# A change to a kernel

A Trainium2 kernel in Tile for eight cores. Each change is traced through the code before it is run; then its result is given, and at the end why.

## The inputs

The reference program's inputs, by name, type and shape, before any split over the cores:

~~~text
L0_attn_a_x: bfloat16 [8, 512, 256]
L0_attn_a_W_q: bfloat16 [256, 256]
L0_attn_a_W_k: bfloat16 [256, 256]
L0_attn_a_W_v: bfloat16 [256, 256]
L0_attn_b_q_w: bfloat16 [16, 64, 256]
L0_attn_b_q_b: bfloat16 [16, 1, 64]
L0_attn_b_k_w: bfloat16 [16, 64, 256]
L0_attn_b_k_b: bfloat16 [16, 1, 64]
L0_attn_b_v_w: bfloat16 [16, 64, 256]
L0_attn_b_v_b: bfloat16 [16, 1, 64]
L0_attn_b_l_w: bfloat16 [256, 1024]
L0_attn_b_l_b: bfloat16 [1, 256]
L0_ffn_W_r: bfloat16 [256, 256]
L0_ffn_W_k: bfloat16 [256, 256]
L0_ffn_W_v: bfloat16 [256, 256]
L0_ffn_mu_r: bfloat16 [256]
L0_ffn_mu_k: bfloat16 [256]
~~~

## The kernel

This version passes the check below.

~~~python
from concourse import bass, mybir
from concourse.masks import make_identity
from concourse.replica_groups import get_dma_mask_from_physical, logical_to_physical_core_id
BF = mybir.dt.bfloat16
F32 = mybir.dt.float32
AF = mybir.ActivationFunctionType
OP = mybir.AluOpType
AX = mybir.AxisListType
ET = mybir.EngineType
CORES = ("core_a", "core_b", "hbm")
def input_shard_spec():
    return {"L0_attn_a_x": (CORES, None, None)}
def kernel(tc, ins, outs):
    nc = tc.nc
    out = outs[0]
    x_in = ins["L0_attn_a_x"]
    with tc.sbuf_pool(name="const", bufs=1) as cst, tc.sbuf_pool(name="rot", bufs=3) as rot, \
            tc.psum_pool(name="ps", bufs=1) as ps, tc.sbuf_pool(name="attn", bufs=2) as at, \
            tc.manual_schedule(engines={ET.PE, ET.Activation, ET.DVE, ET.Pool}):
        def bank(shape, dtype, name):
            return ps.tile(shape, dtype, name=name, tag="s", bufs=4)
        def bank2(shape, dtype, name):
            return ps.tile(shape, dtype, name=name, tag="pp", bufs=2)
        x_sb = cst.tile([128, 4, 256], BF, name="x_sb")
        xr = x_in[0].rearrange("(t p) d -> p t d", p=128)
        nc.sync.dma_start(out=x_sb[:, 0:2, :], in_=xr[:, 0:2, :])
        nc.scalar.dma_start(out=x_sb[:, 2:4, :], in_=xr[:, 2:4, :])
        nat = {}
        def load_nat(key, eng):
            t = cst.tile([128, 2, 256], BF, name="nat_" + key)
            eng.dma_start(out=t[:], in_=ins["L0_attn_a_W_" + key].rearrange("(c p) d -> p c d", p=128))
            nat[key] = t
        load_nat("k", nc.sync)
        load_nat("v", nc.scalar)
        load_nat("q", nc.sync)
        small = cst.tile([20, 128], BF, name="small")
        nc.sync.dma_start(out=small[16:18, :], in_=ins["L0_ffn_mu_r"].rearrange("(c p) -> c p", p=128))
        nc.sync.dma_start(out=small[18:20, :], in_=ins["L0_ffn_mu_k"].rearrange("(c p) -> c p", p=128))
        nc.sync.dma_start(out=small[0:8, :], in_=ins["L0_attn_b_q_b"].rearrange("(c h) o p -> c (h o p)", h=2))
        nc.sync.dma_start(out=small[8:16, :], in_=ins["L0_attn_b_k_b"].rearrange("(c h) o p -> c (h o p)", h=2))
        raw = {}
        for key in ("k", "r", "v"):
            raw[key] = cst.tile([128, 2, 256], BF, name="raw_" + key)
            for dc in range(2):
                nc.sync.dma_start(out=raw[key][:, dc, :], in_=ins["L0_ffn_W_" + key][:, dc * 128 : dc * 128 + 128], transpose=True)
        WB = {k: cst.tile([128, 2, 1024], BF, name="wb_" + k) for k in ("q", "k", "v")}
        for w in ("q", "k", "v"):
            for dc in range(2):
                src = ins["L0_attn_b_%s_w" % w].rearrange("h p d -> (h p) d")
                nc.sync.dma_start(out=WB[w][:, dc, :], in_=src[:, dc * 128 : dc * 128 + 128], transpose=True)
        vb_bc = cst.tile([128, 1024], BF, name="vb_bc")
        lb_bc = cst.tile([128, 256], BF, name="lb_bc")
        nc.sync.dma_start(out=lb_bc[:], in_=ins["L0_attn_b_l_b"].rearrange("o n -> (o n)").partition_broadcast(128))
        nc.sync.dma_start(out=vb_bc[:], in_=ins["L0_attn_b_v_b"].rearrange("h o p -> (o h p)").partition_broadcast(128))
        LWT = cst.tile([128, 8, 256], BF, name="lwt")
        for c in range(8):
            nc.sync.dma_start(out=LWT[:, c, :], in_=ins["L0_attn_b_l_w"][:, c * 128 : c * 128 + 128], transpose=True)
        warm = cst.tile([128, 1], F32, name="warm")
        nhalf = cst.tile([128, 8], F32, name="nhalf")
        nc.vector.memset(nhalf[:], -0.5)
        nc.scalar.activation(out=warm[:], in_=nhalf[:, 0:1], func=AF.Exp)
        ident = cst.tile([128, 128], BF, name="ident")
        make_identity(nc, ident[:])
        ones_c = cst.tile([128, 128], BF, name="ones_c")
        nc.gpsimd.memset(ones_c[:], 1.0 / 512.0)
        every = cst.tile([128, 8, 4, 256], BF, name="every")
        x4 = cst.tile([128, 4, 256], BF, name="x4")
        WT = {k: cst.tile([128, 2, 256], BF, name="wt_" + k) for k in ("q", "k", "v", "fk", "fr", "fv", "fk2", "fr2")}
        smallT = cst.tile([128, 20], F32, name="smallT")
        omu = cst.tile([128, 4], F32, name="omu")
        xT2 = cst.tile([128, 2, 513], BF, name="xT2")
        xT4 = cst.tile([128, 2, 513], BF, name="xT4")
        nc.gpsimd.memset(xT2[:, :, 0:1], 0.0)
        nc.gpsimd.memset(xT4[:, :, 0:1], 0.0)
        class LN:
            def __init__(self, src, xT, off, h, tag):
                self.src, self.xT, self.off, self.h, self.tag = src, xT, off, h, "%s%d" % (tag, h)
                self.st = cst.tile([128, 2, 6], F32, name="st" + self.tag)
                self.mv = cst.tile([128, 2, 2], F32, name="mv" + self.tag)
                self.rs = cst.tile([128, 2], F32, name="rs" + self.tag)
                self.ve = cst.tile([128, 2], F32, name="ve" + self.tag)
                self.xn = cst.tile([128, 2, 256], BF, name="xn" + self.tag)
            def stats(self, i):
                nc.vector.bn_stats(out=self.st[:, i, :], in_=self.src[:, 2 * self.h + i, :])
                nc.vector.bn_aggr(out=self.mv[:, i, :], in_=self.st[:, i, :])
            def pow(self):
                nc.vector.tensor_scalar(out=self.ve[:], in0=self.mv[:, :, 1], scalar1=1e-5, scalar2=None, op0=OP.add)
                nc.gpsimd.tensor_tensor(out=self.rs[:], in0=self.ve[:], in1=nhalf[:, 0:2], op=OP.pow)
            def norm(self):
                for i in range(2):
                    nc.vector.tensor_scalar(
                        out=self.xn[:, i, :], in0=self.src[:, 2 * self.h + i, :], scalar1=self.mv[:, i, 0:1], scalar2=self.rs[:, i : i + 1],
                        op0=OP.subtract, op1=OP.mult,
                    )
            def tr(self):
                self.pt = bank([128, 2, 256], BF, "pt" + self.tag)
                for i in range(2):
                    for dc in range(2):
                        nc.tensor.transpose(self.pt[:, dc, i * 128 : i * 128 + 128], self.xn[:, i, dc * 128 : dc * 128 + 128], ident[:])
            def evac(self, eng):
                o = self.xT[:, :, self.off + self.h * 256 : self.off + self.h * 256 + 256]
                if eng == "v":
                    nc.vector.tensor_copy(out=o, in_=self.pt[:])
                else:
                    nc.scalar.copy(out=o, in_=self.pt[:])
        xT1 = cst.tile([128, 2, 512], BF, name="xT1")
        a0, a1 = LN(x_sb, xT1, 0, 0, "1"), LN(x_sb, xT1, 0, 1, "1")
        for a in (a0, a1):
            a.stats(0)
            a.stats(1)
            a.pow()
        a0.norm()
        a1.norm()
        for n, key in enumerate(("k", "v", "q")):
            pt = (bank, bank2, bank2)[n]([128, 2, 256], BF, "ptw")
            for ec in range(2):
                for dc in range(2):
                    nc.tensor.transpose(pt[:, dc, ec * 128 : ec * 128 + 128], nat[key][:, ec, dc * 128 : dc * 128 + 128], ident[:])
            nc.scalar.copy(out=WT[key][:], in_=pt[:])
        a0.tr()
        a0.evac("s")
        a1.tr()
        a1.evac("v")
        ss = cst.tile([128, 4, 2], F32, name="ss")
        ssc = cst.tile([128, 4, 2], F32, name="ssc")
        rn = cst.tile([128, 4, 2], F32, name="rn")
        qs = cst.tile([128, 4, 256], BF, name="qs")
        kv = cst.tile([128, 4, 256], BF, name="kv")
        pg = ps.tile([128, 2, 512], F32, name="pg", tag="acc")
        PKV, PQ = {}, {}
        def a_mm(t):
            PKV[t] = pkv = bank([128, 512], F32, "pkv")
            PQ[t] = pq = bank2([128, 256], F32, "pq")
            for j, key in ((0, "k"), (1, "q"), (2, "v")):
                for dc in range(2):
                    o = pq[:] if key == "q" else pkv[:, j * 128 : j * 128 + 256]
                    nc.tensor.matmul(o, lhsT=xT1[:, dc, t * 128 : t * 128 + 128], rhs=WT[key][:, dc, :], start=dc == 0 and key != "v", stop=dc == 1, skip_group_check=True)
        def a_norm(t):
            for j, p in ((0, PKV[t][:, 0:256]), (1, PQ[t][:])):
                junk = rot.tile([128, 256], BF, name="junk")
                nc.scalar.activation(out=junk[:], in_=p, func=AF.Square, accum_out=ss[:, t, j : j + 1])
            nc.vector.tensor_scalar(out=ssc[:, t, :], in0=ss[:, t, :], scalar1=1e-24, scalar2=None, op0=OP.max)
            nc.gpsimd.tensor_tensor(out=rn[:, t, :], in0=ssc[:, t, :], in1=nhalf[:, 0:2], op=OP.pow)
        def a_fin(t):
            nc.scalar.copy(out=vsb[:, t, :], in_=PKV[t][:, 256:512])
            nc.vector.scalar_tensor_tensor(out=kv[:, t, :], in0=PKV[t][:, 0:256], scalar=rn[:, t, 0:1], in1=vsb[:, t, :], op0=OP.mult, op1=OP.mult)
            nc.vector.tensor_scalar(out=qs[:, t, :], in0=PQ[t][:], scalar1=rn[:, t, 1:2], scalar2=None, op0=OP.mult)
            nc.tensor.matmul(pg[:, 0, 0:256], lhsT=ones_c[:], rhs=kv[:, t, :], start=t == 0, stop=t == 3)
        vsb = cst.tile([128, 4, 256], BF, name="vsb")
        def fscale(eng, key, dc):
            mu = 2 if key[0] == "k" else 0
            sc = omu[:, mu + dc : mu + dc + 1] if len(key) == 2 else smallT[:, 16 + mu + dc : 17 + mu + dc]
            o, i = WT["f" + key][:, dc, :], raw[key[0]][:, dc, :]
            if eng == "s":
                nc.scalar.activation(out=o, in_=i, func=AF.Copy, scale=sc)
            else:
                eng.tensor_scalar(out=o, in0=i, scalar1=sc, scalar2=None, op0=OP.mult)
        a_mm(0)
        pts = bank([128, 20], BF, "pts")
        nc.tensor.transpose(pts[:], small[:], ident[0:20, 0:20])
        a_mm(1)
        a_norm(0)
        nc.scalar.copy(out=smallT[:], in_=pts[:])
        a_norm(1)
        a_fin(0)
        a_mm(2)
        a_norm(2)
        nc.vector.tensor_scalar(out=omu[:], in0=smallT[:, 16:20], scalar1=-1.0, scalar2=1.0, op0=OP.mult, op1=OP.add)
        a_fin(1)
        a_mm(3)
        a_norm(3)
        a_fin(2)
        a_fin(3)
        for key in ("k", "k2"):
            for dc in range(2):
                fscale("s", key, dc)
        gf = cst.tile([128, 256], BF, name="gf")
        nc.scalar.copy(out=gf[:], in_=pg[:, 0, 0:256])
        x1 = cst.tile([128, 4, 256], BF, name="x1")
        b0, b1 = LN(x1, xT2, 1, 0, "2"), LN(x1, xT2, 1, 1, "2")
        def mk_x1(t, eng):
            tmp = rot.tile([128, 256], BF, name="qg")
            eng.tensor_tensor(out=tmp[:], in0=qs[:, t, :], in1=gf[:], op=OP.mult)
            eng.tensor_tensor(out=x1[:, t, :], in0=tmp[:], in1=x_sb[:, t, :], op=OP.add)
        mk_x1(2, nc.gpsimd)
        mk_x1(0, nc.vector)
        b0.stats(0)
        mk_x1(1, nc.vector)
        b0.stats(1)
        b0.pow()
        mk_x1(3, nc.vector)
        b1.stats(1)
        b1.stats(0)
        b1.pow()
        b0.norm()
        b1.norm()
        for key in ("r", "r2"):
            for dc in range(2):
                fscale("s", key, dc)
        b0.tr()
        b0.evac("s")
        nc.scalar.mul(out=WT["fv"][:], in_=raw["v"][:], mul=0.5)
        b1.tr()
        b1.evac("s")
        class FFN:
            def __init__(self, src, dst, xT, h, tag):
                self.src, self.dst, self.xT, self.h, self.tag = src, dst, xT, h, "%s%d" % (tag, h)
                self.kact = cst.tile([128, 2, 256], BF, name="kact" + self.tag)
                self.rl = cst.tile([128, 2, 256], BF, name="rl" + self.tag)
                self.th = cst.tile([128, 2, 256], BF, name="th" + self.tag)
                self.y = cst.tile([128, 2, 256], BF, name="y" + self.tag)
            def k(self):
                h = self.h
                pk = bank([128, 2, 256], F32, "pk" + self.tag)
                for e in range(2):
                    n = 0
                    for w, off in (("fk", 1), ("fk2", 0)):
                        for dc in range(2):
                            nc.tensor.matmul(pk[:, e, :], lhsT=WT[w][:, dc, e * 128 : e * 128 + 128], rhs=self.xT[:, dc, off + h * 256 : off + h * 256 + 256], start=n == 0 and e == 0, stop=n == 3, skip_group_check=True)
                            n += 1
                    nc.scalar.activation(out=self.rl[:, e, :], in_=pk[:, e, :], func=AF.Relu)
                    nc.vector.tensor_tensor(out=self.kact[:, e, :], in0=self.rl[:, e, :], in1=self.rl[:, e, :], op=OP.mult)
            def r(self):
                pr = bank([128, 2, 256], F32, "pr" + self.tag)
                for i in range(2):
                    t = 2 * self.h + i
                    n = 0
                    for w, off in (("fr", 1), ("fr2", 0)):
                        for dc in range(2):
                            nc.tensor.matmul(pr[:, i, :], lhsT=self.xT[:, dc, off + t * 128 : off + t * 128 + 128], rhs=WT[w][:, dc, :], start=n == 0 and i == 0, stop=n == 3, skip_group_check=True)
                            n += 1
                nc.scalar.activation(out=self.th[:], in_=pr[:], func=AF.Tanh, scale=0.5)
            def o(self):
                self.po = bank2([128, 2, 256], F32, "po" + self.tag)
                for i in range(2):
                    for e in range(2):
                        nc.tensor.matmul(self.po[:, i, :], lhsT=self.kact[:, e, i * 128 : i * 128 + 128], rhs=WT["fv"][:, e, :], start=e == 0 and i == 0, stop=e == 1, skip_group_check=True)
            def fin(self, i):
                t = 2 * self.h + i
                nc.vector.scalar_tensor_tensor(out=self.y[:, i, :], in0=self.th[:, i, :], scalar=1.0, in1=self.po[:, i, :], op0=OP.add, op1=OP.mult)
                nc.vector.tensor_tensor(out=self.dst[:, t, :], in0=self.y[:, i, :], in1=self.src[:, t, :], op=OP.add)
        x2 = cst.tile([128, 4, 256], BF, name="x2")
        f0, f1 = FFN(x1, x2, xT2, 0, "2"), FFN(x1, x2, xT2, 1, "2")
        xT3 = cst.tile([128, 2, 512], BF, name="xT3")
        c0, c1 = LN(x2, xT3, 0, 0, "3"), LN(x2, xT3, 0, 1, "3")
        f0.k()
        f0.r()
        f1.k()
        f0.o()
        f1.r()
        for i in range(2):
            f0.fin(i)
            c0.stats(i)
        c0.pow()
        f1.o()
        for i in range(2):
            f1.fin(i)
            c1.stats(i)
        c1.pow()
        c0.norm()
        c1.norm()
        c0.tr()
        c0.evac("s")
        c1.tr()
        c1.evac("s")
        x3 = cst.tile([128, 4, 256], BF, name="x3")
        vv = cst.tile([128, 8, 4, 128], BF, name="vv")
        x2b = cst.tile([128, 4, 256], BF, name="x2b")
        lsum = cst.tile([128, 8, 4, 2], F32, name="lsum")
        rinv = cst.tile([128, 8, 4, 2], F32, name="rinv")
        acc_t = ps.tile([128, 2, 512], F32, name="acc", tag="acc")
        acc = acc_t[:].rearrange("p b (i d) -> p (b i) d", i=2)
        QT, KT, E, VS, PC, CT, PV = {}, {}, {}, {}, {}, {}, {}
        def proj(hp, w):
            pp = bank2([128, 512], F32, "pp" + w)
            for dc in range(2):
                nc.tensor.matmul(pp[:], lhsT=WB[w][:, dc, hp * 128 : hp * 128 + 128], rhs=xT3[:, dc, :], start=dc == 0, stop=dc == 1)
            d = at.tile([128, 512], BF, name=w + "T")
            b = hp + (8 if w == "k" else 0)
            if w == "k" and hp == 0:
                nc.scalar.activation(out=d[:], in_=pp[:], func=AF.Identity, bias=smallT[:, b : b + 1])
            else:
                nc.vector.tensor_scalar(out=d[:], in0=pp[:], scalar1=smallT[:, b : b + 1], scalar2=None, op0=OP.add)
            (QT if w == "q" else KT)[hp] = d
        def vproj(hp):
            pp = bank2([128, 4, 128], F32, "ppv")
            for t in range(4):
                for dc in range(2):
                    nc.tensor.matmul(pp[:, t, :], lhsT=xT3[:, dc, t * 128 : t * 128 + 128], rhs=WB["v"][:, dc, hp * 128 : hp * 128 + 128], start=dc == 0 and t == 0, stop=dc == 1, skip_group_check=True)
            nc.vector.tensor_tensor(
                out=vv[:, hp], in0=pp[:], in1=vb_bc[:, hp * 128 : hp * 128 + 128].unsqueeze(1).to_broadcast([128, 4, 128]), op=OP.add)
        S = {}
        def scores(g):
            hp, kb = divmod(g, 4)
            for h in range(2):
                s = bank([128, 512], F32, "sc")
                r = slice(h * 64, h * 64 + 64)
                nc.tensor.matmul(s[:], lhsT=KT[hp][r, kb * 128 : kb * 128 + 128], rhs=QT[hp][r, :], start=True, stop=True)
                S[g, h] = s
        def exps(g):
            hp, kb = divmod(g, 4)
            if kb == 0:
                E[hp] = [at.tile([128, 4, 512], BF, name="E%d" % h, bufs=3) for h in range(2)]
                VS[hp] = at.tile([128, 4, 128], BF, name="vs")
            for h in range(2):
                nc.scalar.activation(out=E[hp][h][:, kb, :], in_=S.pop((g, h))[:], func=AF.Exp, scale=0.125, accum_out=lsum[:, hp, kb, h : h + 1])
        def vscale(hp, kbs):
            k0, k1 = kbs
            nc.vector.reciprocal(out=rinv[:, hp, k0:k1, :], in_=lsum[:, hp, k0:k1, :])
            for kb in range(k0, k1):
                nc.gpsimd.tensor_tensor(
                    out=VS[hp][:, kb, :].rearrange("p (h c) -> p h c", h=2),
                    in0=vv[:, hp, kb, :].rearrange("p (h c) -> p h c", h=2),
                    in1=rinv[:, hp, kb, :].unsqueeze(2).to_broadcast([128, 2, 64]),
                    op=OP.mult,
                )
        def av(hp, kbs):
            if kbs[0] == 0:
                PC[hp] = bank2([128, 512], F32, "pc")
            for kb in range(*kbs):
                for h in range(2):
                    nc.tensor.matmul(PC[hp][h * 64 : h * 64 + 64, :], lhsT=VS[hp][:, kb, h * 64 : h * 64 + 64], rhs=E[hp][h][:, kb, :], start=kb == 0, stop=kb == 3)
        def ctx_evac(hp, split=False):
            CT[hp] = at.tile([128, 512], BF, name="cT")
            if split:
                nc.vector.tensor_copy(out=CT[hp][:, 0:256], in_=PC[hp][:, 0:256])
                nc.scalar.copy(out=CT[hp][:, 256:512], in_=PC[hp][:, 256:512])
            else:
                nc.vector.tensor_copy(out=CT[hp][:], in_=PC[hp][:])
        def outp(hp, ts):
            for t in range(*ts):
                nc.tensor.matmul(acc[:, t, :], lhsT=CT[hp][:, t * 128 : t * 128 + 128], rhs=LWT[:, hp, :], start=(hp == 0 and t % 2 == 0), stop=hp == 7, skip_group_check=True)
        proj(0, "q")
        proj(0, "k")
        for t in range(4):
            nc.gpsimd.tensor_tensor(out=x2b[:, t, :], in0=x2[:, t, :], in1=lb_bc[:], op=OP.add)
        scores(0)
        for g in range(32):
            hp, kb = divmod(g, 4)
            if kb == 3 and hp < 7:
                nc.gpsimd.memset(every[:, hp + 1], 0.0)
            if g < 31 and kb < 3:
                scores(g + 1)
            exps(g)
            if hp < 7:
                if kb == 0:
                    if hp >= 1:
                        vscale(hp - 1, (0, 4))
                    proj(hp + 1, "q")
                elif kb == 1:
                    proj(hp + 1, "k")
                    if hp >= 2:
                        outp(hp - 2, (0, 2))
                elif kb == 2:
                    vproj(hp)
                    if hp >= 2:
                        outp(hp - 2, (2, 4))
                else:
                    scores(g + 1)
                    if hp >= 1:
                        av(hp - 1, (0, 4))
                        ctx_evac(hp - 1)
            else:
                if kb == 0:
                    vscale(6, (0, 4))
                    vproj(7)
                    outp(5, (0, 4))
                elif kb == 1:
                    av(6, (0, 4))
                    ctx_evac(6)
                    vscale(7, (0, 1))
                elif kb == 2:
                    vscale(7, (1, 2))
                    outp(6, (0, 4))
                    av(7, (0, 1))
                else:
                    vscale(7, (2, 3))
                    av(7, (1, 2))
        vscale(7, (3, 4))
        av(7, (2, 4))
        ctx_evac(7, True)
        outp(7, (0, 4))
        d0, d1 = LN(x3, xT4, 1, 0, "4"), LN(x3, xT4, 1, 1, "4")
        g0, g1 = FFN(x3, x4, xT4, 0, "4"), FFN(x3, x4, xT4, 1, "4")
        for d in (d0, d1):
            for i in range(2):
                t = 2 * d.h + i
                nc.vector.tensor_tensor(out=x3[:, t, :], in0=acc[:, t, :], in1=x2b[:, t, :], op=OP.add)
                d.stats(i)
            d.pow()
        d0.norm()
        d1.norm()
        d0.tr()
        d0.evac("s")
        d1.tr()
        d1.evac("s")
        g0.k()
        g0.r()
        g1.k()
        g0.o()
        g1.r()
        g0.fin(0)
        g0.fin(1)
        g1.o()
        g1.fin(0)
        g1.fin(1)
        pieces = ((0, 2), (2, 4))
        with tc.collective(replica_groups=[list(range(8))], shared_outs=[every[:]], sems=len(pieces)) as cc:
            for arm in tc.SwitchCoreId([ET.Pool], n=128):
                rank = arm.logical % 8
                base = arm.logical - rank
                here = arm.pa.phys
                root = logical_to_physical_core_id(base, 0)
                if rank == 0:
                    cc.wait_entry_barrier(synchronizes=[every[:]])
                    for j, (p0, p1) in enumerate(pieces):
                        total = 0
                        for r in range(1, 8):
                            total += bin(get_dma_mask_from_physical(logical_to_physical_core_id(base + r, 0), root)).count("1")
                        cc.wait_inc(cc.sems[j], total, acquire=[every[:, :, p0:p1, :]])
                else:
                    for j, (p0, p1) in enumerate(pieces):
                        cc.remote_dma(
                            every[:, rank, p0:p1, :].rearrange("p t d -> p (t d)"), x4[:, p0:p1, :].rearrange("p t d -> p (t d)"),
                            remote_sem=cc.sems[j], pid=root % 8, routing_id=arm.pa.rid,
                            dma_engine_mask=get_dma_mask_from_physical(here, root))
        for j, (p0, p1) in enumerate(pieces):
            for t in range(p0, p1):
                rows = slice(t * 128, t * 128 + 128)
                nc.sync.dma_start(out=out[0, rows, :], in_=x4[:, t, :])
                nc.sync.dma_start(out=out[1:8, rows, :].rearrange("b p d -> p b d"), in_=every[:, 1:8, t, :])
~~~

## The check

Each version is built for the chip and then run in the instruction-level simulator with its race detector on. The run must end, and the outputs must be finite and agree with the reference within bounds. A version can fail by a data race, a semaphore race, a deadlock, NaN or inf, wrong values, a read of memory that it has not written, or a refusal by the build. The simulator fills memory that was never written with NaN and refuses most reads of bytes that still belong to an earlier tile. Tile gives a tile its slot at its first write; tiles of one tag take their slots in the order in which the code first writes them, while other ready work may be reordered; a deadlock over slots is found when the kernel is built.

## Change 1, to the kernel above

~~~diff
--- before.py
+++ after.py
@@ -59,8 +59,16 @@
         nhalf = cst.tile([128, 8], F32, name="nhalf")
         nc.vector.memset(nhalf[:], -0.5)
         nc.scalar.activation(out=warm[:], in_=nhalf[:, 0:1], func=AF.Exp)
+        zeros = cst.tile([128, 512], BF, name="zeros")
+        nc.vector.memset(zeros[:], 0.0)
         ident = cst.tile([128, 128], BF, name="ident")
         make_identity(nc, ident[:])
+        acc_t = ps.tile([128, 2, 512], F32, name="acc", tag="acc")
+        acc = acc_t[:].rearrange("p b (i d) -> p (b i) d", i=2)
+        def keep_warm(n):
+            for _ in range(n):
+                nc.tensor.matmul(acc_t[:, 1, :], lhsT=zeros[:, 0:128], rhs=zeros[:], start=True, stop=True, skip_group_check=True)
+        keep_warm(6)
         ones_c = cst.tile([128, 128], BF, name="ones_c")
         nc.gpsimd.memset(ones_c[:], 1.0 / 512.0)
         every = cst.tile([128, 8, 4, 256], BF, name="every")
@@ -80,10 +88,11 @@
                 self.rs = cst.tile([128, 2], F32, name="rs" + self.tag)
                 self.ve = cst.tile([128, 2], F32, name="ve" + self.tag)
                 self.xn = cst.tile([128, 2, 256], BF, name="xn" + self.tag)
-            def stats(self, i):
+            def bn(self, i):
                 nc.vector.bn_stats(out=self.st[:, i, :], in_=self.src[:, 2 * self.h + i, :])
-                nc.vector.bn_aggr(out=self.mv[:, i, :], in_=self.st[:, i, :])
             def pow(self):
+                for i in range(2):
+                    nc.vector.bn_aggr(out=self.mv[:, i, :], in_=self.st[:, i, :])
                 nc.vector.tensor_scalar(out=self.ve[:], in0=self.mv[:, :, 1], scalar1=1e-5, scalar2=None, op0=OP.add)
                 nc.gpsimd.tensor_tensor(out=self.rs[:], in0=self.ve[:], in1=nhalf[:, 0:2], op=OP.pow)
             def norm(self):
@@ -106,8 +115,8 @@
         xT1 = cst.tile([128, 2, 512], BF, name="xT1")
         a0, a1 = LN(x_sb, xT1, 0, 0, "1"), LN(x_sb, xT1, 0, 1, "1")
         for a in (a0, a1):
-            a.stats(0)
-            a.stats(1)
+            a.bn(0)
+            a.bn(1)
             a.pow()
         a0.norm()
         a1.norm()
@@ -117,8 +126,10 @@
                 for dc in range(2):
                     nc.tensor.transpose(pt[:, dc, ec * 128 : ec * 128 + 128], nat[key][:, ec, dc * 128 : dc * 128 + 128], ident[:])
             nc.scalar.copy(out=WT[key][:], in_=pt[:])
+        keep_warm(3)
         a0.tr()
         a0.evac("s")
+        keep_warm(1)
         a1.tr()
         a1.evac("v")
         ss = cst.tile([128, 4, 2], F32, name="ss")
@@ -126,82 +137,89 @@
         rn = cst.tile([128, 4, 2], F32, name="rn")
         qs = cst.tile([128, 4, 256], BF, name="qs")
         kv = cst.tile([128, 4, 256], BF, name="kv")
-        pg = ps.tile([128, 2, 512], F32, name="pg", tag="acc")
+        pg = acc_t[:, 0, 0:256]
         PKV, PQ = {}, {}
         def a_mm(t):
             PKV[t] = pkv = bank([128, 512], F32, "pkv")
-            PQ[t] = pq = bank2([128, 256], F32, "pq")
+            if t % 2 == 0:
+                two = bank2([128, 2, 256], F32, "pq")
+                PQ[t], PQ[t + 1] = two[:, 0, :], two[:, 1, :]
             for j, key in ((0, "k"), (1, "q"), (2, "v")):
                 for dc in range(2):
-                    o = pq[:] if key == "q" else pkv[:, j * 128 : j * 128 + 256]
-                    nc.tensor.matmul(o, lhsT=xT1[:, dc, t * 128 : t * 128 + 128], rhs=WT[key][:, dc, :], start=dc == 0 and key != "v", stop=dc == 1, skip_group_check=True)
-        def a_norm(t):
-            for j, p in ((0, PKV[t][:, 0:256]), (1, PQ[t][:])):
+                    o = PQ[t] if key == "q" else pkv[:, j * 128 : j * 128 + 256]
+                    st = dc == 0 and (key == "k" or (key == "q" and t % 2 == 0))
+                    nc.tensor.matmul(o, lhsT=xT1[:, dc, t * 128 : t * 128 + 128], rhs=WT[key][:, dc, :], start=st, stop=dc == 1, skip_group_check=True)
+        def a_sq(t):
+            for j, p in ((0, PKV[t][:, 0:256]), (1, PQ[t])):
                 junk = rot.tile([128, 256], BF, name="junk")
                 nc.scalar.activation(out=junk[:], in_=p, func=AF.Square, accum_out=ss[:, t, j : j + 1])
+        def a_pow(t):
             nc.vector.tensor_scalar(out=ssc[:, t, :], in0=ss[:, t, :], scalar1=1e-24, scalar2=None, op0=OP.max)
             nc.gpsimd.tensor_tensor(out=rn[:, t, :], in0=ssc[:, t, :], in1=nhalf[:, 0:2], op=OP.pow)
-        def a_fin(t):
-            nc.scalar.copy(out=vsb[:, t, :], in_=PKV[t][:, 256:512])
-            nc.vector.scalar_tensor_tensor(out=kv[:, t, :], in0=PKV[t][:, 0:256], scalar=rn[:, t, 0:1], in1=vsb[:, t, :], op0=OP.mult, op1=OP.mult)
-            nc.vector.tensor_scalar(out=qs[:, t, :], in0=PQ[t][:], scalar1=rn[:, t, 1:2], scalar2=None, op0=OP.mult)
-            nc.tensor.matmul(pg[:, 0, 0:256], lhsT=ones_c[:], rhs=kv[:, t, :], start=t == 0, stop=t == 3)
-        vsb = cst.tile([128, 4, 256], BF, name="vsb")
-        def fscale(eng, key, dc):
+        def a_kv(t):
+            nc.vector.scalar_tensor_tensor(out=kv[:, t, :], in0=PKV[t][:, 0:256], scalar=rn[:, t, 0:1], in1=PKV[t][:, 256:512], op0=OP.mult, op1=OP.mult)
+            nc.tensor.matmul(pg, lhsT=ones_c[:], rhs=kv[:, t, :], start=t == 0, stop=t == 3)
+        def a_qs(t):
+            nc.vector.tensor_scalar(out=qs[:, t, :], in0=PQ[t], scalar1=rn[:, t, 1:2], scalar2=None, op0=OP.mult)
+        def fscale(key, dc):
             mu = 2 if key[0] == "k" else 0
             sc = omu[:, mu + dc : mu + dc + 1] if len(key) == 2 else smallT[:, 16 + mu + dc : 17 + mu + dc]
-            o, i = WT["f" + key][:, dc, :], raw[key[0]][:, dc, :]
-            if eng == "s":
-                nc.scalar.activation(out=o, in_=i, func=AF.Copy, scale=sc)
-            else:
-                eng.tensor_scalar(out=o, in0=i, scalar1=sc, scalar2=None, op0=OP.mult)
+            nc.scalar.activation(out=WT["f" + key][:, dc, :], in_=raw[key[0]][:, dc, :], func=AF.Copy, scale=sc)
         a_mm(0)
-        pts = bank([128, 20], BF, "pts")
+        a_mm(1)
+        pts = ps.tile([128, 20], BF, name="pts", tag="s", bufs=4)
+        a_sq(0)
+        a_pow(0)
+        a_sq(1)
+        a_pow(1)
+        a_mm(2)
+        a_mm(3)
+        keep_warm(2)
+        a_kv(0)
+        a_sq(2)
+        a_pow(2)
+        a_qs(0)
+        a_sq(3)
+        a_kv(1)
+        a_pow(3)
+        a_qs(1)
+        a_kv(2)
+        a_qs(2)
+        a_kv(3)
         nc.tensor.transpose(pts[:], small[:], ident[0:20, 0:20])
-        a_mm(1)
-        a_norm(0)
         nc.scalar.copy(out=smallT[:], in_=pts[:])
-        a_norm(1)
-        a_fin(0)
-        a_mm(2)
-        a_norm(2)
-        nc.vector.tensor_scalar(out=omu[:], in0=smallT[:, 16:20], scalar1=-1.0, scalar2=1.0, op0=OP.mult, op1=OP.add)
-        a_fin(1)
-        a_mm(3)
-        a_norm(3)
-        a_fin(2)
-        a_fin(3)
-        for key in ("k", "k2"):
+        nc.gpsimd.tensor_scalar(out=omu[:], in0=smallT[:, 16:20], scalar1=-1.0, scalar2=1.0, op0=OP.mult, op1=OP.add)
+        a_qs(3)
+        gf = cst.tile([128, 256], BF, name="gf")
+        nc.scalar.copy(out=gf[:], in_=pg)
+        for key in ("k", "k2", "r", "r2"):
             for dc in range(2):
-                fscale("s", key, dc)
-        gf = cst.tile([128, 256], BF, name="gf")
-        nc.scalar.copy(out=gf[:], in_=pg[:, 0, 0:256])
+                fscale(key, dc)
+        keep_warm(8)
         x1 = cst.tile([128, 4, 256], BF, name="x1")
         b0, b1 = LN(x1, xT2, 1, 0, "2"), LN(x1, xT2, 1, 1, "2")
-        def mk_x1(t, eng):
-            tmp = rot.tile([128, 256], BF, name="qg")
-            eng.tensor_tensor(out=tmp[:], in0=qs[:, t, :], in1=gf[:], op=OP.mult)
-            eng.tensor_tensor(out=x1[:, t, :], in0=tmp[:], in1=x_sb[:, t, :], op=OP.add)
-        mk_x1(2, nc.gpsimd)
-        mk_x1(0, nc.vector)
-        b0.stats(0)
-        mk_x1(1, nc.vector)
-        b0.stats(1)
+        QG = {}
+        def x1_mul(t, eng, g):
+            QG[t] = rot.tile([128, 256], BF, name="qg", bufs=4)
+            eng.tensor_tensor(out=QG[t][:], in0=qs[:, t, :], in1=g, op=OP.mult)
+        def x1_add(t, eng):
+            eng.tensor_tensor(out=x1[:, t, :], in0=QG[t][:], in1=x_sb[:, t, :], op=OP.add)
+        x1_mul(0, nc.vector, pg)
+        x1_mul(1, nc.vector, gf[:])
+        x1_mul(2, nc.gpsimd, gf[:])
+        x1_add(2, nc.gpsimd)
+        x1_add(0, nc.vector)
+        x1_add(1, nc.vector)
+        b0.bn(0)
+        b0.bn(1)
         b0.pow()
-        mk_x1(3, nc.vector)
-        b1.stats(1)
-        b1.stats(0)
+        x1_mul(3, nc.vector, gf[:])
+        b1.bn(0)
+        x1_add(3, nc.vector)
+        b0.norm()
+        b1.bn(1)
         b1.pow()
-        b0.norm()
         b1.norm()
-        for key in ("r", "r2"):
-            for dc in range(2):
-                fscale("s", key, dc)
-        b0.tr()
-        b0.evac("s")
-        nc.scalar.mul(out=WT["fv"][:], in_=raw["v"][:], mul=0.5)
-        b1.tr()
-        b1.evac("s")
         class FFN:
             def __init__(self, src, dst, xT, h, tag):
                 self.src, self.dst, self.xT, self.h, self.tag = src, dst, xT, h, "%s%d" % (tag, h)
@@ -235,41 +253,51 @@
                 for i in range(2):
                     for e in range(2):
                         nc.tensor.matmul(self.po[:, i, :], lhsT=self.kact[:, e, i * 128 : i * 128 + 128], rhs=WT["fv"][:, e, :], start=e == 0 and i == 0, stop=e == 1, skip_group_check=True)
-            def fin(self, i):
-                t = 2 * self.h + i
-                nc.vector.scalar_tensor_tensor(out=self.y[:, i, :], in0=self.th[:, i, :], scalar=1.0, in1=self.po[:, i, :], op0=OP.add, op1=OP.mult)
-                nc.vector.tensor_tensor(out=self.dst[:, t, :], in0=self.y[:, i, :], in1=self.src[:, t, :], op=OP.add)
+            def fin(self):
+                for i in range(2):
+                    nc.vector.scalar_tensor_tensor(out=self.y[:, i, :], in0=self.th[:, i, :], scalar=1.0, in1=self.po[:, i, :], op0=OP.add, op1=OP.mult)
+                for i in range(2):
+                    t = 2 * self.h + i
+                    nc.vector.tensor_tensor(out=self.dst[:, t, :], in0=self.y[:, i, :], in1=self.src[:, t, :], op=OP.add)
         x2 = cst.tile([128, 4, 256], BF, name="x2")
         f0, f1 = FFN(x1, x2, xT2, 0, "2"), FFN(x1, x2, xT2, 1, "2")
         xT3 = cst.tile([128, 2, 512], BF, name="xT3")
         c0, c1 = LN(x2, xT3, 0, 0, "3"), LN(x2, xT3, 0, 1, "3")
-        f0.k()
-        f0.r()
-        f1.k()
-        f0.o()
-        f1.r()
-        for i in range(2):
-            f0.fin(i)
-            c0.stats(i)
-        c0.pow()
-        f1.o()
-        for i in range(2):
-            f1.fin(i)
-            c1.stats(i)
-        c1.pow()
+        def ffn_flow(l0, l1, f0, f1, tail0, tail1):
+            l0.tr()
+            l0.evac("s")
+            f0.k()
+            l1.tr()
+            l1.evac("s")
+            f0.r()
+            f0.o()
+            f1.k()
+            f0.fin()
+            tail0()
+            f1.r()
+            f1.o()
+            f1.fin()
+            tail1()
+        def ln3(c):
+            def go():
+                c.bn(0)
+                c.bn(1)
+                c.pow()
+            return go
+        nc.scalar.mul(out=WT["fv"][:], in_=raw["v"][:], mul=0.5)
+        ffn_flow(b0, b1, f0, f1, ln3(c0), ln3(c1))
+        keep_warm(9)
         c0.norm()
         c1.norm()
         c0.tr()
         c0.evac("s")
         c1.tr()
-        c1.evac("s")
+        c1.evac("v")
         x3 = cst.tile([128, 4, 256], BF, name="x3")
         vv = cst.tile([128, 8, 4, 128], BF, name="vv")
         x2b = cst.tile([128, 4, 256], BF, name="x2b")
         lsum = cst.tile([128, 8, 4, 2], F32, name="lsum")
         rinv = cst.tile([128, 8, 4, 2], F32, name="rinv")
-        acc_t = ps.tile([128, 2, 512], F32, name="acc", tag="acc")
-        acc = acc_t[:].rearrange("p b (i d) -> p (b i) d", i=2)
         QT, KT, E, VS, PC, CT, PV = {}, {}, {}, {}, {}, {}, {}
         def proj(hp, w):
             pp = bank2([128, 512], F32, "pp" + w)
@@ -380,30 +408,23 @@
         av(7, (2, 4))
         ctx_evac(7, True)
         outp(7, (0, 4))
+        spare = bank([128, 512], F32, "spare")
+        def keep_warm_tail(n):
+            for _ in range(n):
+                nc.tensor.matmul(spare[:], lhsT=zeros[:, 0:128], rhs=zeros[:], start=True, stop=True, skip_group_check=True)
         d0, d1 = LN(x3, xT4, 1, 0, "4"), LN(x3, xT4, 1, 1, "4")
         g0, g1 = FFN(x3, x4, xT4, 0, "4"), FFN(x3, x4, xT4, 1, "4")
         for d in (d0, d1):
             for i in range(2):
                 t = 2 * d.h + i
                 nc.vector.tensor_tensor(out=x3[:, t, :], in0=acc[:, t, :], in1=x2b[:, t, :], op=OP.add)
-                d.stats(i)
+            d.bn(0)
+            d.bn(1)
             d.pow()
+        keep_warm_tail(9)
         d0.norm()
         d1.norm()
-        d0.tr()
-        d0.evac("s")
-        d1.tr()
-        d1.evac("s")
-        g0.k()
-        g0.r()
-        g1.k()
-        g0.o()
-        g1.r()
-        g0.fin(0)
-        g0.fin(1)
-        g1.o()
-        g1.fin(0)
-        g1.fin(1)
+        ffn_flow(d0, d1, g0, g1, lambda: None, lambda: None)
         pieces = ((0, 2), (2, 4))
         with tc.collective(replica_groups=[list(range(8))], shared_outs=[every[:]], sems=len(pieces)) as cc:
             for arm in tc.SwitchCoreId([ET.Pool], n=128):
~~~

### Trace

1. The diff, hunk by hunk.
   - Early setup: new SBUF `zeros` (1 KiB per partition); `acc_t` (tag "acc", two banks) moves to the start; `keep_warm` writes `acc_t[:, 1, :]`.
   - `LN`: `stats` becomes `bn`, and `bn_aggr` moves into `pow`.
   - Callers of a0/a1 use `bn`; `keep_warm(3)` and `keep_warm(1)` surround the transposes.
   - Attention a: `pg` becomes `acc_t[:, 0, 0:256]`; two `pq` halves share one "pp" bank; `vsb` goes; `a_norm`/`a_fin` split into `a_sq`, `a_pow`, `a_kv`, `a_qs`; `pts` moves after `a_kv(3)`; `omu` moves to Pool.
   - x1: `x1_mul`/`x1_add`, "qg" with four buffers; t=0 reads `pg` directly.
   - FFN: `fin` handles both i; `ffn_flow` reorders transposes and matmuls; `c1.evac` moves to DVE; the later `acc_t` goes.
   - Tail: `spare` (tag "s") and `keep_warm_tail(9)`, then `ffn_flow`.

2. PSUM space. Tag "s" takes 4 banks, "pp" takes 2, and "acc" takes `[128, 2, 512]` F32 = 4096 bytes = 2 banks. The total is 8, as before, with one "acc" tile now instead of `pg` followed by `acc`.

3. Does `keep_warm` disturb `pg`? It writes bank 1 of `acc_t`; `pg` lies in bank 0. The Trainium skill's PSUM page states that a starting matmul clears bits only in the 2 KiB bank it writes, so the `pg` sum over t=0..3 keeps its bits. `zeros` is filled by `nc.vector.memset(zeros[:], 0.0)` before the first matmul. Later `outp` uses `start=(hp == 0 and t % 2 == 0)`: t=0 restarts bank 0 and t=2 restarts bank 1, so no warm product remains.

4. Do the shared `pq` halves accumulate correctly? For t=0, q, dc=0 the flag is true and clears the bank; dc=1 adds. For t=1, dc=0 the flag is false, but columns 256..511 have clear bits, so it overwrites; dc=1 adds. The pair t=2,3 repeats this in the next "pp" slot. The v half of `pkv` has `st` false at both dc and follows the k start, which cleared its columns. This closes.

5. Slots of tag "s" by first write: ptw(k) 0, pt10 1, pt11 2, pkv0 3, pkv1 0, pkv2 1, pkv3 2, pts 3. The last needs pkv0 released; its final reader is `a_kv(0)`, which needs `a_pow(0)` and `a_sq(0)`, all issued earlier, and the transpose into `pts` is written after `a_kv(3)`. Tag "pp": ptw(v) 0, ptw(q) 1, pair 0/1 in 0, pair 2/3 in 1; each former owner is released by a `WT` copy. No cycle arises.

6. Operand legality of the new `a_kv`. The line is `scalar_tensor_tensor(out=kv[:, t, :], in0=PKV[t][:, 0:256], scalar=rn[:, t, 0:1], in1=PKV[t][:, 256:512], op0=OP.mult, op1=OP.mult)` on `nc.vector`. `PKV[t]` comes from `bank`, which is `ps.tile` in the PSUM pool. So in0 is 256 fp32 of a PSUM bank and in1 is the other 256 fp32 of that bank; only `rn` is in SBUF, and it is a pointer scalar. The removed line `nc.scalar.copy(out=vsb[:, t, :], in_=PKV[t][:, 256:512])` had put v in SBUF first, and the old in1 was `vsb[:, t, :]`.

7. Is that pair allowed? The Trainium skill's PSUM page says a VectorE instruction may take at most one tensor input from PSUM; with two, the chip reads the second as zeros and signals nothing. Pointer scalars are not counted, and this operation is not one of the exempt match pairs. So all four calls, t=0 to t=3, break the rule on every schedule.

8. What follows if it were run as the chip does it: in1 is zero, `kv[:, t, :]` is zero for every t, `pg` sums zeros to zero, and `gf` is zero. Then `x1 = qs * 0 + x_sb = x_sb`: the first attention term disappears and the finite output misses it. If the builder checks the operand rule, the kernel stops earlier, when the first `a_kv(0)` is built.

9. Other new operands. `x1_mul(0, nc.vector, pg)` has in0 `qs` in SBUF and one PSUM input. `fin` reads `th` in SBUF and `po` in PSUM. The Pool `omu` reads `smallT`, in SBUF, and `x1_mul(2, nc.gpsimd, gf[:])` reads `gf`, also SBUF, so Pool touches no PSUM. `QG` tiles are written for 0, 1, 2, 3 and fit four slots.

10. Removed names: `stats`, `a_norm`, `a_fin`, `mk_x1` and `fin(i)` have no callers left; both tail calls use `bn` and `ffn_flow`. `pow` runs `bn_aggr` for both i after both `bn` calls in every caller, so `mv` is filled before `ve`.

11. `ffn_flow` data: h=0 evacuates `xT2` columns 1..256; `f0.k` reads 1..256 and 0..255, with column 0 set by memset. `f1` reads 257..512 and 256..511 after both evacuations. `WT["fv"]` is written before the call. `f1.k` takes the slot of the first transpose tile, already evacuated. PE, ACT and DVE orders agree: `l1.tr` waits only for `b1.norm`, which DVE has ahead of the `kact` products.

12. `spare` has a writer and no reader; its slot passes on once the matmuls finish, and nothing takes a value from it.

13. Weighing: the banks, flags, slots and orders close. The two PSUM inputs of `a_kv` do not, and they are certain and met first, at t=0. Two outcomes remain: refusal of the illegal operand pair at build, or finite values lacking the attention term. Since the rule is a static property of the operands' memories and a build comes before any run, refusal is ranked first and wrong values second. The forecast is a failure at the build.

Verdict before the run: the build refuses it (chance of passing: 9 in 100).

### Result

The version was refused by the build.

~~~text
AssertionError: scalar_tensor_tensor: in0 and in1 cannot both be in PSUM; an instruction reads at most one non-scalar input from PSUM (copy one to SBUF first)
~~~

## Trying a fix

Steps 6 and 7 already found this fault: the refused `scalar_tensor_tensor` is `a_kv`, whose in0 `PKV[t][:, 0:256]` and in1 `PKV[t][:, 256:512]` both lie in PSUM. One must reach SBUF first; ScalarE's copy into `vsb` supplies it and leaves the split order intact.

~~~diff
--- before.py
+++ after.py
@@ -157,6 +157,8 @@
             nc.vector.tensor_scalar(out=ssc[:, t, :], in0=ss[:, t, :], scalar1=1e-24, scalar2=None, op0=OP.max)
             nc.gpsimd.tensor_tensor(out=rn[:, t, :], in0=ssc[:, t, :], in1=nhalf[:, 0:2], op=OP.pow)
+        vsb = cst.tile([128, 4, 256], BF, name="vsb")
         def a_kv(t):
-            nc.vector.scalar_tensor_tensor(out=kv[:, t, :], in0=PKV[t][:, 0:256], scalar=rn[:, t, 0:1], in1=PKV[t][:, 256:512], op0=OP.mult, op1=OP.mult)
+            nc.scalar.copy(out=vsb[:, t, :], in_=PKV[t][:, 256:512])
+            nc.vector.scalar_tensor_tensor(out=kv[:, t, :], in0=PKV[t][:, 0:256], scalar=rn[:, t, 0:1], in1=vsb[:, t, :], op0=OP.mult, op1=OP.mult)
             nc.tensor.matmul(pg, lhsT=ones_c[:], rhs=kv[:, t, :], start=t == 0, stop=t == 3)
         def a_qs(t):
~~~

Each `a_kv(t)` now has one PSUM tensor input, and no other printed operation has two. The ScalarE order becomes squares 0 and 1, copy 0, squares 2 and 3, copies 1 to 3, then `smallT`; each copy waits only for matmuls written earlier, so no cycle arises. `vsb` costs 2 KiB per partition, as before. The remaining risk is a fault in the reordered schedule or tail that the early refusal hid. Chance of passing: 87 in 100.

The patched version passed the check.

The pass confirms that the patched version builds and that its result stays within the bounds; it was not run on a chip. The patch cures the fault for the check: v is read from SBUF as bf16. It gives up the change's direct PSUM read of v, and `a_kv(1)` now also waits for `a_sq(3)`, because ScalarE's copy of `PKV[1]` is queued behind it. No other printed place needs mending, and no hunk was tested alone.

## Why change 1 failed

The deciding rule is that a VectorE instruction takes at most one tensor input from PSUM, with pointer scalars left out of the count. It comes from the Trainium skill's PSUM page, and the message shows that the build asserts it. Before the change, `a_fin` kept it: the ScalarE copy moved v to SBUF, and only the k half was read from PSUM.

On a chip. The build refuses this version, so no program exists and nothing reaches a chip.

The trace in hindsight. The forecast was right. Steps 6 and 7 decided it and hold: both memories were named, the removed `vsb` copy was found, and the rule was applied to all four calls.

Step 11 is incomplete where it says "`l1.tr` waits only for `b1.norm`". By step 5's rotation its tile `pt21` takes slot 2, so it also needs `pkv3` released after `a_sq(3)` and `a_kv(3)`, and on PE it is queued behind `f0.k`. Neither wait depends on `l1.tr`, so that step's conclusion stands.

Step 13 left open whether the build checks the operand rule or finite wrong values follow, and chose refusal by inference; the message settles that the builder checks it. The refusal tested none of the banks, flags and slots of steps 2 to 5. The patched version keeps them and passed, which agrees with those steps without testing any of them alone.

To carry over. When a change gives a VectorE instruction a new PSUM input, for example by dropping a copy to SBUF, list the memory of every tensor input of that instruction: at most one may be in PSUM, pointer scalars and the exempt match pairs aside.
